# Per-head-half key transposes on 64-row tiles in `Chunk.keys`, with matching evacuation and decay scaling into `kd`

A Trainium2 kernel in Tile, reviewed for correctness before it was run.

## The reference

~~~python
import numpy as np
import jax
import jax.numpy as jnp
def _softmax(x, axis=-1):
    return jax.nn.softmax(x, axis=axis)
def _gelu(x):
    return jax.nn.gelu(x, approximate=True)
def _silu(x):
    return jax.nn.silu(x)
def _sigmoid(x):
    return jax.nn.sigmoid(x)
def _layernorm(x, axis=-1, eps=1e-05):
    m = jnp.mean(x, axis=axis, keepdims=True)
    v = jnp.var(x, axis=axis, keepdims=True)
    return (x - m) / jnp.sqrt(v + eps)
def _scatter_add(tgt, idx, src, axis=0):
    return tgt.at[idx].add(src)
def _segment_sum(src, seg, n):
    return jax.ops.segment_sum(src, seg, n)
kernel_name = 'mk_adaln_d1_jaxref_r4_bb4f68'
def setup_inputs(seed: int=0):
    np.random.seed(seed)
    _w = jnp.asarray
    def _L0_attn_setup():
        import jax, jax.numpy as jnp
        import numpy as np
        B, N, D = (2, 2048, 256)
        H, Dh = (16, 64)
        P = H * Dh
        EPS = 1e-06
        DECAY_BIAS_SHIFT = 2.0
        def _elu_plus_one(x):
            return jax.nn.elu(x) + 1.0
        def _ssd_scan(q, k, v, a, eps):
            qT = jnp.moveaxis(q, 2, 0)
            kT = jnp.moveaxis(k, 2, 0)
            vT = jnp.moveaxis(v, 2, 0)
            aT = jnp.moveaxis(a, 2, 0)
            Bb, Hh, _, Dk = q.shape
            Dv = v.shape[-1]
            S0 = jnp.zeros((Bb, Hh, Dk, Dv), q.dtype)
            z0 = jnp.zeros((Bb, Hh, Dk), q.dtype)
            def step(carry, inp):
                S, z = carry
                qt, kt, vt, at = inp
                S = at[..., None, None] * S + kt[..., :, None] * vt[..., None, :]
                z = at[..., None] * z + kt
                num = jnp.einsum('bhk,bhkv->bhv', qt, S)
                den = jnp.einsum('bhk,bhk->bh', qt, z) + eps
                return ((S, z), num / den[..., None])
            _, outT = jax.lax.scan(step, (S0, z0), (qT, kT, vT, aT))
            return jnp.moveaxis(outT, 0, 2)
        key = jax.random.key(seed)
        ks = jax.random.split(key, 7)
        s_in = 1.0 / np.sqrt(D)
        s_out = 1.0 / np.sqrt(P)
        return {'x': jax.random.normal(ks[0], (B, N, D), jnp.float32), 'Wq': jax.random.normal(ks[1], (D, P), jnp.float32) * s_in, 'Wk': jax.random.normal(ks[2], (D, P), jnp.float32) * s_in, 'Wv': jax.random.normal(ks[3], (D, P), jnp.float32) * s_in, 'Wo': jax.random.normal(ks[4], (P, D), jnp.float32) * s_out, 'Wa': jax.random.normal(ks[5], (D, H), jnp.float32) * s_in, 'ba': jnp.zeros((H,), jnp.float32)}
    _L0_attn_in = _L0_attn_setup()
    def _L0_ffn_setup():
        import jax, jax.numpy as jnp
        import numpy as np
        B, S, D, E, K = (4, 512, 256, 8, 2)
        EPS, W_THRES, TEMP = (0.0001, 0.1, 1.0)
        key = jax.random.key(seed)
        k1, k2, k3, k4, k5 = jax.random.split(key, 5)
        x = jax.random.normal(k1, (B, S, D), dtype=jnp.float32)
        gate_W = jax.random.normal(k2, (D, E), dtype=jnp.float32) * 0.02
        gate_b = jnp.zeros((E,), dtype=jnp.float32)
        expert_W = jax.random.normal(k3, (E, D, D), dtype=jnp.float32) * 0.02
        expert_b = jnp.zeros((E, D), dtype=jnp.float32)
        return {'x': x, 'gate_W': gate_W, 'gate_b': gate_b, 'expert_W': expert_W, 'expert_b': expert_b}
    _L0_ffn_in = _L0_ffn_setup()
    _L0_c = _w((lambda *s: np.random.randn(*s).astype(np.float32) * 0.05)(8, 256))
    _L0_wmod = _w((lambda *s: np.random.randn(*s).astype(np.float32) * 0.05)(256, 6 * 256) * 256 ** (-0.5))
    _d = {'L0_attn_x': _L0_attn_in['x'], 'L0_attn_Wq': _L0_attn_in['Wq'], 'L0_attn_Wk': _L0_attn_in['Wk'], 'L0_attn_Wv': _L0_attn_in['Wv'], 'L0_attn_Wo': _L0_attn_in['Wo'], 'L0_attn_Wa': _L0_attn_in['Wa'], 'L0_attn_ba': _L0_attn_in['ba'], 'L0_ffn_gate_W': _L0_ffn_in['gate_W'], 'L0_ffn_gate_b': _L0_ffn_in['gate_b'], 'L0_ffn_expert_W': _L0_ffn_in['expert_W'], 'L0_ffn_expert_b': _L0_ffn_in['expert_b'], 'L0_c': _L0_c, 'L0_wmod': _L0_wmod}
    _x0 = _d['L0_attn_x']
    _d['L0_attn_x'] = jax.random.normal(jax.random.fold_in(jax.random.key(seed), 1), (8, 2048, 256), dtype=_x0.dtype)
    del _x0
    return _d
def reference(L0_attn_x, L0_attn_Wq, L0_attn_Wk, L0_attn_Wv, L0_attn_Wo, L0_attn_Wa, L0_attn_ba, L0_ffn_gate_W, L0_ffn_gate_b, L0_ffn_expert_W, L0_ffn_expert_b, L0_c, L0_wmod):
    def _L0_attn_ref(x, Wq, Wk, Wv, Wo, Wa, ba):
        import jax, jax.numpy as jnp
        import numpy as np
        B, N, D = (2, 2048, 256)
        H, Dh = (16, 64)
        P = H * Dh
        EPS = 1e-06
        DECAY_BIAS_SHIFT = 2.0
        def _elu_plus_one(x):
            return jax.nn.elu(x) + 1.0
        def _ssd_scan(q, k, v, a, eps):
            qT = jnp.moveaxis(q, 2, 0)
            kT = jnp.moveaxis(k, 2, 0)
            vT = jnp.moveaxis(v, 2, 0)
            aT = jnp.moveaxis(a, 2, 0)
            Bb, Hh, _, Dk = q.shape
            Dv = v.shape[-1]
            S0 = jnp.zeros((Bb, Hh, Dk, Dv), q.dtype)
            z0 = jnp.zeros((Bb, Hh, Dk), q.dtype)
            def step(carry, inp):
                S, z = carry
                qt, kt, vt, at = inp
                S = at[..., None, None] * S + kt[..., :, None] * vt[..., None, :]
                z = at[..., None] * z + kt
                num = jnp.einsum('bhk,bhkv->bhv', qt, S)
                den = jnp.einsum('bhk,bhk->bh', qt, z) + eps
                return ((S, z), num / den[..., None])
            _, outT = jax.lax.scan(step, (S0, z0), (qT, kT, vT, aT))
            return jnp.moveaxis(outT, 0, 2)
        b, n, _ = x.shape
        q = (x @ Wq).reshape(b, n, H, Dh).transpose(0, 2, 1, 3)
        k = (x @ Wk).reshape(b, n, H, Dh).transpose(0, 2, 1, 3)
        v = (x @ Wv).reshape(b, n, H, Dh).transpose(0, 2, 1, 3)
        q = _elu_plus_one(q)
        k = _elu_plus_one(k)
        a = jax.nn.sigmoid(x @ Wa + ba + DECAY_BIAS_SHIFT)
        a = a.transpose(0, 2, 1)
        out = _ssd_scan(q, k, v, a, EPS)
        out = out.transpose(0, 2, 1, 3).reshape(b, n, P)
        return out @ Wo
    def _L0_ffn_ref(x, gate_W, gate_b, expert_W, expert_b):
        import jax, jax.numpy as jnp
        import numpy as np
        B, S, D, E, K = (4, 512, 256, 8, 2)
        EPS, W_THRES, TEMP = (0.0001, 0.1, 1.0)
        scores = jnp.maximum((x @ gate_W + gate_b) / TEMP, EPS)
        p = jax.nn.softmax(scores, axis=-1)
        _, topk_idx = jax.lax.top_k(p, K)
        topk_mask = jax.nn.one_hot(topk_idx, E, dtype=p.dtype).sum(-2) > 0
        w = jnp.maximum(p, W_THRES)
        w_gather = jnp.take_along_axis(w, topk_idx, axis=-1)
        total = jax.lax.stop_gradient(w_gather.sum(-1, keepdims=True))
        w = w / total
        comb = jnp.where(topk_mask, w, jnp.zeros_like(w))
        y = jnp.einsum('bsd,edf->bsef', x, expert_W) + expert_b
        out = jnp.einsum('bsef,bse->bsf', y, comb) / K
        return out
    x = L0_attn_x
    mod = (_silu(L0_c) @ L0_wmod).reshape(L0_c.shape[0], 6, 1, -1)
    sa, ca, ga, sb, cb, gb = (mod[:, 0], mod[:, 1], mod[:, 2], mod[:, 3], mod[:, 4], mod[:, 5])
    ga = (2 * (ga >= 0) - 1) * jnp.maximum(jnp.abs(ga), 0.25)
    gb = (2 * (gb >= 0) - 1) * jnp.maximum(jnp.abs(gb), 0.25)
    h = _layernorm(x, axis=-1) * (1 + ca) + sa
    x = x + ga * _L0_attn_ref(h, L0_attn_Wq, L0_attn_Wk, L0_attn_Wv, L0_attn_Wo, L0_attn_Wa, L0_attn_ba)
    h = _layernorm(x, axis=-1) * (1 + cb) + sb
    x = x + gb * _L0_ffn_ref(h, L0_ffn_gate_W, L0_ffn_gate_b, L0_ffn_expert_W, L0_ffn_expert_b)
    return x
_drawn_inputs = setup_inputs
def setup_inputs(seed=0):
    import zlib
    import numpy as np
    out = dict(_drawn_inputs(seed))
    spreads = {'L0_attn_ba': (0.0, 2.0), 'L0_ffn_gate_b': (0.0, 0.453), 'L0_ffn_expert_b': (0.0, 0.8)}
    factors = {'L0_attn_Wq': 21.962, 'L0_attn_Wk': 7.636, 'L0_attn_Wa': 3.105}
    for name, (base, spread) in spreads.items():
        noise = np.random.default_rng([zlib.crc32(name.encode()), seed]).standard_normal(out[name].shape)
        drawn = base * np.exp(spread * noise) if base else spread * noise
        out[name] = jnp.asarray(drawn.astype(out[name].dtype))
    for name, factor in factors.items():
        out[name] = (out[name] * factor).astype(out[name].dtype)
    return out
~~~

## The kernel before

This version passed the check below.

~~~python
from contextlib import ExitStack
import concourse.bass as bass
import concourse.tile as tile
from concourse import mybir
from concourse.masks import make_identity
from concourse._compat import with_exitstack
F32 = mybir.dt.float32
AF = mybir.ActivationFunctionType
ALU = mybir.AluOpType
AX = mybir.AxisListType
P = 128
C = 128
G = 2
GT = G * C
DH = 64
LN_EPS = 1e-5
ATTN_EPS = 1e-6
DECAY_SHIFT = 2.0
W_MIN = 0.1
SCORE_MIN = 1e-4
TOP_K = 2
@with_exitstack
def adaln_block_kernel(
    ctx: ExitStack,
    tc: tile.TileContext,
    x: bass.AP,
    wq: bass.AP,
    wk: bass.AP,
    wv: bass.AP,
    wo: bass.AP,
    wa: bass.AP,
    ba: bass.AP,
    gate_w: bass.AP,
    gate_b: bass.AP,
    expert_w: bass.AP,
    expert_b: bass.AP,
    c: bass.AP,
    wmod: bass.AP,
    out: bass.AP,
):
    nc = tc.nc
    B, N, D = x.shape
    F = wq.shape[1]
    H = F // DH
    NP = H // 2
    KD = D // P
    E = gate_w.shape[1]
    NG = N // GT
    cpool = ctx.enter_context(tc.tile_pool(name="cpool", bufs=1))
    psum = ctx.enter_context(tc.tile_pool(name="psum", bufs=2, space=bass.MemoryType.PSUM))
    dram = ctx.enter_context(tc.tile_pool(name="dram", bufs=3, space=bass.MemoryType.DRAM))
    def mm_tile(name):
        return psum.tile([P, 512], F32, tag="mm", name=name, bufs=3)
    def sm_tile(name):
        return psum.tile([P, 4, C], F32, tag="sm", name=name, bufs=2)
    def sc_tile(name):
        return psum.tile([P, 4, C], F32, tag="sc", name=name, bufs=3)
    nc.scalar.preload_act_table_set("natural_log_exp_and_others")
    ident = cpool.tile([P, P], F32, tag="ident", name="ident")
    make_identity(nc, ident)
    ones = cpool.tile([P, P], F32, tag="ones", name="ones")
    nc.gpsimd.memset(ones, 1.0)
    sel = cpool.tile([P, 2, 32], F32, tag="sel", name="sel")
    nc.gpsimd.memset(sel, 0.0)
    for u in range(2):
        for q in range(2):
            nc.gpsimd.memset(sel[q * DH : (q + 1) * DH, u, 2 * q + u : 2 * q + u + 1], 1.0)
    firsts = cpool.tile([P, G, E], F32, tag="firsts", name="firsts")
    for e in range(E):
        nc.vector.memset(firsts[:, :, e : e + 1], float(E - e))
    c_sb = cpool.tile([B, D], F32, tag="c_sb", name="c_sb")
    nc.sync.dma_start(out=c_sb, in_=c)
    wgate_sb = cpool.tile([P, KD, 2, D], F32, tag="wgate_sb", name="wgate_sb")
    wmod_v = wmod.rearrange("(k p) (n s d) -> p k n s d", p=P, n=2, d=D)
    for k in range(KD):
        nc.scalar.dma_start(out=wgate_sb[:, k], in_=wmod_v[:, k, :, 2, :])
    def weights(ap, cols, name, eng):
        t = cpool.tile([P, ap.shape[0] // P, cols], F32, tag=name, name=name)
        eng.dma_start(out=t, in_=ap.rearrange("(k p) f -> p k f", p=P))
        return t
    silu = cpool.tile([B, D], F32, tag="silu", name="silu")
    nc.vector.tensor_scalar(silu, c_sb, -80.0, None, ALU.max)
    nc.scalar.activation(silu, silu, AF.Exp, scale=-1.0)
    nc.vector.tensor_scalar(silu, silu, 1.0, None, ALU.add)
    nc.vector.reciprocal(silu, silu)
    nc.vector.tensor_mul(silu, silu, c_sb)
    pt = mm_tile("pt_silu")
    for k in range(KD):
        nc.tensor.transpose(pt[:, k * B : (k + 1) * B], silu[:, k * P : (k + 1) * P], ident[:B, :B])
    siluT = cpool.tile([P, KD, B], F32, tag="siluT", name="siluT")
    nc.vector.tensor_copy(siluT.rearrange("p k b -> p (k b)"), pt[:, : KD * B])
    modT = {}
    with tc.tile_pool(name="early", bufs=1) as early:
        wmod_sb = early.tile([P, KD, 4, D], F32, tag="wmod_sb", name="wmod_sb")
        for n in range(2):
            for k in range(KD):
                nc.scalar.dma_start(
                    out=wmod_sb[:, k, 2 * n : 2 * n + 2, :], in_=wmod_v[:, k, n, 0:2, :]
                )
        pm = mm_tile("pm_mod")
        for n, which in enumerate((0, 1, 3, 4)):
            t = cpool.tile([P, KD, B], F32, tag=f"modT{which}", name=f"modT{which}")
            modT[which] = t
            for half in range(KD):
                col = (n * KD + half) * B
                for k in range(KD):
                    nc.tensor.matmul(
                        pm[:, col : col + B],
                        wmod_sb[:, k, n, half * P : (half + 1) * P],
                        siluT[:, k, :],
                        start=(k == 0),
                        stop=(k == KD - 1),
                    )
            nc.vector.tensor_scalar(
                t.rearrange("p k b -> p (k b)"),
                pm[:, n * KD * B : (n + 1) * KD * B],
                float(n % 2),
                None,
                ALU.add,
            )
    wk2 = ctx.enter_context(tc.tile_pool(name="wk2", bufs=2))
    def load_x(b, g):
        xt = wk2.tile([P, G, D], F32, tag="xt", name=f"xt_{b}_{g}", bufs=4)
        nc.sync.dma_start(
            out=xt, in_=x[b, g * GT : (g + 1) * GT, :].rearrange("(c p) d -> p c d", p=P)
        )
        return xt
    wa_raw = weights(wa, H, "wa_raw", nc.scalar)
    wa_sb = cpool.tile([P, KD, 32], F32, tag="wa_sb", name="wa_sb")
    nc.gpsimd.memset(wa_sb, 0.0)
    bias_a = cpool.tile([G * 32, 1], F32, tag="bias_a", name="bias_a")
    nc.gpsimd.memset(bias_a, 0.0)
    for k in range(KD):
        nc.vector.tensor_copy(
            wa_sb[:, k, :H].rearrange("p (q j) -> p q j", q=2),
            wa_raw[:, k, :].rearrange("p (j q) -> p q j", q=2),
        )
    for r in range(2 * G):
        row = (r // 2) * 32 + (r % 2) * NP
        nc.sync.dma_start(
            out=bias_a[row : row + NP, :],
            in_=ba.rearrange("(j q o) -> q j o", q=2, o=1)[r % 2],
        )
    wq_sb = weights(wq, F, "wq_sb", nc.sync)
    wk_sb = weights(wk, F, "wk_sb", nc.scalar)
    wv_sb = weights(wv, F, "wv_sb", nc.sync)
    wo_sb = weights(wo, D, "wo_sb", nc.scalar)
    gate_sb = weights(gate_w, E, "gate_sb", nc.scalar)
    gateb_sb = cpool.tile([P, E], F32, tag="gateb_sb", name="gateb_sb")
    nc.sync.dma_start(out=gateb_sb, in_=gate_b.partition_broadcast(P))
    ew_sb = cpool.tile([P, KD, E, D], F32, tag="ew_sb", name="ew_sb")
    for k in range(KD):
        (nc.sync, nc.scalar)[k % 2].dma_start(
            out=ew_sb[:, k], in_=expert_w[:, k * P : (k + 1) * P, :].rearrange("e p f -> p e f")
        )
    eb_sb = cpool.tile([E, D], F32, tag="eb_sb", name="eb_sb")
    nc.sync.dma_start(out=eb_sb, in_=expert_b)
    nc.vector.tensor_scalar(bias_a, bias_a, DECAY_SHIFT, None, ALU.add)
    def gates(b):
        col = wk2.tile([P, KD, P], F32, tag="gcol", name=f"gcol_{b}", bufs=1)
        nc.gpsimd.tensor_copy(col, siluT[:, :, b : b + 1].to_broadcast([P, KD, P]))
        pg = mm_tile(f"pg_{b}")
        for n in range(2):
            for k in range(KD):
                nc.tensor.matmul(
                    pg[:, n * D : (n + 1) * D],
                    col[:, k, :],
                    wgate_sb[:, k, n, :],
                    start=(k == 0),
                    stop=(k == KD - 1),
                )
        sign = wk2.tile([P, 2 * D], F32, tag="low", name=f"gsign_{b}")
        nc.vector.tensor_scalar(sign, pg, 0.0, 2.0, ALU.is_ge, ALU.mult)
        ab = wk2.tile([P, 2 * D], F32, tag="low", name=f"gabs_{b}")
        nc.scalar.activation(ab, pg, AF.Abs)
        nc.vector.tensor_scalar(ab, ab, 0.25, None, ALU.max)
        gt = wk2.tile([P, 2 * D], F32, tag="gt", name=f"gt_{b}", bufs=2)
        nc.vector.scalar_tensor_tensor(gt, sign, 1.0, ab, ALU.subtract, ALU.mult)
        nc.vector.tensor_scalar(gt[:, D:], gt[:, D:], 1.0 / TOP_K, None, ALU.mult)
        return gt.rearrange("p (n d) -> p n d", n=2)
    def norm_stats(sides, tag):
        k = len(sides)
        mv = wk2.tile([P, 2 * G, 2], F32, tag="mv", name=f"mv_{tag}")
        for i, xt in enumerate(sides):
            for ch in range(G):
                st = wk2.tile([P, 6], F32, tag="st", name=f"st_{tag}_{i}_{ch}", bufs=4)
                nc.vector.bn_stats(st, xt[:, ch, :])
                nc.vector.bn_aggr(mv[:, i * G + ch, :], st)
        v = wk2.tile([P, 2 * G], F32, tag="lnv", name=f"lnv_{tag}")
        y = wk2.tile([P, 2 * G], F32, tag="lny", name=f"lny_{tag}")
        n = k * G
        nc.vector.tensor_scalar(v[:, :n], mv[:, :n, 1], LN_EPS, None, ALU.add)
        nc.scalar.activation(y[:, :n], v[:, :n], AF.Ln)
        nc.scalar.activation(y[:, :n], y[:, :n], AF.Exp, scale=-0.5)
        return sides, mv, v, y, n
    def norm_rows(stats, tag):
        sides, mv, v, y, n = stats
        t = wk2.tile([P, 2 * G], F32, tag="lnt", name=f"lnt_{tag}")
        nc.vector.tensor_mul(t[:, :n], v[:, :n], y[:, :n])
        nc.vector.tensor_mul(t[:, :n], t[:, :n], y[:, :n])
        nc.vector.tensor_scalar(t[:, :n], t[:, :n], -0.5, 1.5, ALU.mult, ALU.add)
        nc.vector.tensor_mul(y[:, :n], y[:, :n], t[:, :n])
        rows = []
        for i, xt in enumerate(sides):
            rows.append([])
            for ch in range(G):
                r = wk2.tile([P, D], F32, tag="lnn", name=f"lnn_{tag}_{i}_{ch}", bufs=4)
                at = i * G + ch
                nc.vector.tensor_scalar(
                    r, xt[:, ch, :], mv[:, at, 0:1], y[:, at : at + 1], ALU.subtract, ALU.mult
                )
                rows[-1].append(r)
        return rows
    def modulated(rows, b, shift, scale, tag):
        pn = mm_tile(f"pn_{tag}")
        for ch in range(G):
            for half in range(KD):
                nc.tensor.transpose(
                    pn[:, half * GT + ch * C : half * GT + (ch + 1) * C],
                    rows[ch][:, half * P : (half + 1) * P],
                    ident,
                )
        hT = wk2.tile([P, KD, GT], F32, tag=f"hT{shift}", name=f"hT_{tag}")
        for half in range(KD):
            nc.scalar.activation(
                hT[:, half, :],
                pn[:, half * GT : (half + 1) * GT],
                AF.Identity,
                bias=modT[shift][:, half, b : b + 1],
                scale=modT[scale][:, half, b : b + 1],
            )
        return hT
    def project(hT, nm, tag):
        w = wq_sb if nm == "q" else wk_sb
        r = wk2.tile([P, NP, GT], F32, tag=f"{nm}T", name=f"{nm}T_{tag}")
        yield r
        for jj in range(0, NP, 2):
            pp = mm_tile(f"p{nm}_{tag}_{jj}")
            for j in range(2):
                for k in range(KD):
                    nc.tensor.matmul(
                        pp[:, j * GT : (j + 1) * GT],
                        w[:, k, (jj + j) * P : (jj + j + 1) * P],
                        hT[:, k, :],
                        start=(k == 0),
                        stop=(k == KD - 1),
                    )
            low = wk2.tile([P, 2 * GT], F32, tag="low", name=f"low{nm}_{tag}_{jj}", bufs=2)
            high = r[:, jj : jj + 2, :].rearrange("p j t -> p (j t)")
            nc.scalar.activation(low, pp, AF.Relu, scale=-1.0)
            nc.scalar.activation(low, low, AF.Exp, scale=-1.0)
            nc.vector.scalar_tensor_tensor(high, pp, 0.0, low, ALU.max, ALU.add)
            yield
    R2 = G * 32
    def decays(hT, tag):
        pa = mm_tile(f"pa_{tag}")
        for k in range(KD):
            for ch in range(G):
                nc.tensor.matmul(
                    pa[ch * 32 : (ch + 1) * 32, :C],
                    wa_sb[:, k, :],
                    hT[:, k, ch * C : (ch + 1) * C],
                    start=(k == 0),
                    stop=(k == KD - 1),
                )
        y = wk2.tile([R2, C], F32, tag="ay", name=f"ay_{tag}", bufs=1)
        nc.vector.tensor_scalar(y, pa[:R2, :C], bias_a, 0.0, ALU.add, ALU.min)
        e = wk2.tile([R2, C], F32, tag="ae", name=f"ae_{tag}", bufs=1)
        nc.scalar.activation(e, pa[:R2, :C], AF.Abs, bias=bias_a)
        nc.scalar.activation(e, e, AF.Exp, scale=-1.0)
        nc.scalar.activation(e, e, AF.Ln, bias=1.0)
        nc.vector.tensor_sub(e, e, y)
        le = wk2.tile([R2, 2, C], F32, tag="le", name=f"le_{tag}", bufs=2)
        nc.vector.tensor_tensor_scan(le[:, 0, :], ones[:R2, :C], e, 0.0, ALU.mult, ALU.add)
        nc.scalar.activation(le[:, 1, :], le[:, 0, :], AF.Exp, scale=-1.0)
        led = dram.tile([2, R2, C], F32, tag="led", name=f"led_{tag}")
        nc.sync.dma_start(out=led.rearrange("n r t -> r n t"), in_=le)
        left = wk2.tile([R2, C], F32, tag="left", name=f"left_{tag}", bufs=1)
        nc.vector.tensor_scalar(left, le[:, 0, :], le[:, 0, C - 1 : C], None, ALU.subtract)
        nc.scalar.activation(left, left, AF.Exp)
        a = wk2.tile([R2, C], F32, tag="aa", name=f"aa_{tag}", bufs=1)
        nc.scalar.activation(a, e, AF.Exp, scale=-1.0)
        ad = dram.tile([H, G, C], F32, tag="ad", name=f"ad_{tag}")
        for ch in range(G):
            nc.sync.dma_start(out=ad[:, ch, :], in_=a[ch * 32 : ch * 32 + H, :])
        return le, left, led, ad
    def by_token(le, left, tag):
        pc = mm_tile(f"pc_{tag}")
        nc.tensor.transpose(pc[:, :R2], le[:, 0, :], ident[:R2, :R2])
        nc.tensor.transpose(pc[:, R2 : 2 * R2], left, ident[:R2, :R2])
        lt = wk2.tile([P, 2, G, 32], F32, tag="lt", name=f"lt_{tag}")
        nc.vector.tensor_copy(lt.rearrange("p n c r -> p (n c r)"), pc[:, : 2 * R2])
        return lt
    def spread_pairs(dst, src):
        for q in range(2):
            nc.sync.dma_start(
                out=dst[q * DH : (q + 1) * DH],
                in_=src[q * NP : (q + 1) * NP].partition_broadcast(DH),
            )
    def chunk_decays(led, lt, ch, tag):
        dec = wk2.tile([P, H, C], F32, tag="dec", name=f"dec_{tag}", bufs=2)
        nc.sync.dma_start(out=dec, in_=led[0, ch * 32 : ch * 32 + H, :].partition_broadcast(P))
        el = wk2.tile([P, NP, C], F32, tag="el", name=f"el_{tag}", bufs=2)
        spread_pairs(el, led[1, ch * 32 : ch * 32 + H, :])
        yield dec, el
        nc.gpsimd.affine_select(
            out=dec, in_=dec, compare_op=ALU.is_ge, fill=1e30, base=0,
            pattern=[[0, H], [1, C]], channel_multiplier=-1,
        )
        for h in range(H):
            nc.scalar.activation(
                dec[:, h, :], dec[:, h, :], AF.Exp, scale=-1.0, bias=lt[:, 0, ch, h : h + 1]
            )
            if h % 4 == 3:
                yield
    def key_sums(kT, ad, z, tag):
        at = wk2.tile([P, NP, GT], F32, tag="at", name=f"at_{tag}", bufs=1)
        spread_pairs(at, ad.rearrange("h c t -> h (c t)"))
        zz = wk2.tile([P, NP, GT], F32, tag="zz", name=f"zz_{tag}", bufs=1)
        z_new = wk2.tile([P, NP], F32, tag="z", name=f"z_{tag}")
        yield zz, z_new
        for j in range(NP):
            nc.vector.tensor_tensor_scan(
                zz[:, j, :],
                at[:, j, :],
                kT[:, j, :],
                0.0 if z is None else z[:, j : j + 1],
                ALU.mult,
                ALU.add,
            )
            if j % 2:
                nc.vector.tensor_copy(z_new[:, j - 1 : j + 1], zz[:, j - 1 : j + 1, GT - 1])
                yield
    def denominators(qT, zz, tag):
        pd = mm_tile(f"pd_{tag}")
        for u in range(2):
            for g in range(4):
                nc.tensor.matmul(
                    pd[g * 32 : (g + 1) * 32, :GT],
                    sel[:, u, :],
                    zz[:, 2 * g + u, :],
                    start=(u == 0),
                    stop=(u == 1),
                )
        rd = wk2.tile([P, GT], F32, tag="rd", name=f"rd_{tag}", bufs=1)
        nc.vector.tensor_scalar(rd, pd[:, :GT], ATTN_EPS, None, ALU.add)
        nc.vector.reciprocal(rd, rd)
        rdd = dram.tile([P, GT], F32, tag="rdd", name=f"rdd_{tag}")
        nc.sync.dma_start(out=rdd, in_=rd)
        rbs = []
        for ch in range(G):
            rb = wk2.tile([P, NP, C], F32, tag="rb", name=f"rb_{tag}_{ch}", bufs=2)
            for q in range(2):
                for u in range(2):
                    nc.sync.dma_start(
                        out=rb.rearrange("p (g u) t -> p g u t", u=2)[
                            q * DH : (q + 1) * DH, :, u, :
                        ],
                        in_=rdd.rearrange("(g r) t -> r g t", g=4)[
                            2 * q + u, :, ch * C : (ch + 1) * C
                        ].partition_broadcast(DH),
                    )
            rbs.append(rb)
        return rbs
    class Chunk:
        def __init__(self, cur, ch, S, last, gt, tag):
            self.xt, self.hT, self.qT, self.kT, self.lt = (
                cur.xt, cur.hT, cur.qT, cur.kT, cur.lt
            )
            self.dec, self.el = cur.dec_el[ch]
            self.whole, self.rb = cur.whole[ch], cur.rb[ch]
            self.ch, self.S, self.last, self.gt, self.tag = ch, S, last, gt, tag
            self.tok = slice(ch * C, (ch + 1) * C)
            self.oT = wk2.tile([P, NP, C], F32, tag="oT", name=f"oT_{tag}", bufs=1)
        def scores(self, half):
            sc = [sc_tile(f"sc_{self.tag}_{half}_{q}") for q in range(2)]
            for i in range(4):
                for q in range(2):
                    rows = slice(q * DH, (q + 1) * DH)
                    nc.tensor.matmul(
                        sc[q][:, i, :],
                        self.kT[rows, half * 4 + i, self.tok],
                        self.qT[rows, half * 4 + i, self.tok],
                        start=True,
                        stop=True,
                    )
            for q in range(2):
                w4 = self.dec[:, q * NP + half * 4 : q * NP + half * 4 + 4, :]
                nc.vector.tensor_mul(w4, sc[q], w4)
        def keys(self):
            if self.last:
                return
            self.kd = wk2.tile([P, H, DH], F32, tag="kd", name=f"kd_{self.tag}", bufs=1)
            for i in range(2):
                pk = mm_tile(f"pk_{self.tag}_{i}")
                for j in range(4):
                    nc.tensor.transpose(
                        pk[:, j * P : (j + 1) * P], self.kT[:, i * 4 + j, self.tok], ident
                    )
                nc.vector.tensor_mul(
                    self.kd[:, i * 8 : (i + 1) * 8, :].rearrange("p (j q) d -> p j q d", q=2),
                    pk.rearrange("p (j q d) -> p j q d", q=2, d=DH),
                    self.lt[:, 1, self.ch, :H]
                    .rearrange("p (q j) -> p j q", q=2)[:, i * 4 : i * 4 + 4, :]
                    .unsqueeze(3)
                    .to_broadcast([P, 4, 2, DH]),
                )
        def values(self, i):
            if i == 0:
                self.v = wk2.tile([P, F], F32, tag="v", name=f"v_{self.tag}")
            pv = mm_tile(f"pv_{self.tag}_{i}")
            for k in range(KD):
                nc.tensor.matmul(
                    pv,
                    self.hT[:, k, self.tok],
                    wv_sb[:, k, i * 512 : (i + 1) * 512],
                    start=(k == 0),
                    stop=(k == KD - 1),
                )
            nc.scalar.copy(self.v[:, i * 512 : (i + 1) * 512], pv)
        def outputs(self, half):
            po = sm_tile(f"po_{self.tag}_{half}")
            if self.S is not None:
                for i in range(4):
                    for q in range(2):
                        rows = slice(q * DH, (q + 1) * DH)
                        nc.tensor.matmul(
                            po[rows, i, :],
                            self.S[rows, half * 4 + i, :],
                            self.el[rows, half * 4 + i, :],
                            start=(i == 0),
                            stop=False,
                            skip_group_check=True,
                        )
            for i in range(4):
                for q in range(2):
                    j = half * 4 + i
                    h = 2 * j + q
                    nc.tensor.matmul(
                        po[q * DH : (q + 1) * DH, i, :],
                        self.v[:, h * DH : (h + 1) * DH],
                        self.dec[:, q * NP + j, :],
                        start=(self.S is None and i == 0),
                        stop=True,
                        skip_group_check=True,
                    )
            nc.vector.tensor_mul(
                self.oT[:, half * 4 : half * 4 + 4, :],
                po,
                self.rb[:, half * 4 : half * 4 + 4, :],
            )
        def state(self):
            if self.last:
                return None
            S_new = wk2.tile([P, NP, DH], F32, tag="S", name=f"S_{self.tag}")
            if self.S is not None:
                nc.gpsimd.tensor_mul(
                    S_new, self.S, self.whole.unsqueeze(2).to_broadcast([P, NP, DH])
                )
            ps = sm_tile(f"ps_{self.tag}").rearrange("p i t -> p (i t)").rearrange(
                "p (j d) -> p j d", d=DH
            )
            for j in range(NP):
                for q in range(2):
                    h = 2 * j + q
                    nc.tensor.matmul(
                        ps[q * DH : (q + 1) * DH, j, :],
                        self.kd[:, h, :],
                        self.v[:, h * DH : (h + 1) * DH],
                        start=True,
                        stop=True,
                    )
            if self.S is None:
                nc.vector.tensor_copy(S_new, ps)
            else:
                nc.vector.tensor_add(S_new, ps, S_new)
            return S_new
        def project(self):
            pw = mm_tile(f"pw_{self.tag}")
            for j in range(NP):
                nc.tensor.matmul(
                    pw[:, :D], self.oT[:, j, :], wo_sb[:, j, :], start=(j == 0), stop=(j == NP - 1)
                )
            dx = wk2.tile([P, D], F32, tag="dx", name=f"dx_{self.tag}", bufs=1)
            nc.vector.tensor_mul(dx, pw[:, :D], self.gt[:, 0, :])
            nc.gpsimd.tensor_add(self.xt[:, self.ch, :], self.xt[:, self.ch, :], dx)
    def routing(h2T, tag):
        pg = mm_tile(f"pgate_{tag}")
        for ch in range(G):
            for k in range(KD):
                nc.tensor.matmul(
                    pg[:, ch * E : (ch + 1) * E],
                    h2T[:, k, ch * C : (ch + 1) * C],
                    gate_sb[:, k, :],
                    start=(k == 0),
                    stop=(k == KD - 1),
                )
        def small(nm, cols=E):
            return wk2.tile([P, G, cols], F32, tag=f"r{nm}", name=f"r{nm}_{tag}")
        def wide(ap):
            return ap.to_broadcast([P, G, E])
        p, col, mark, taken, picked = (
            small("p"), small("col", 1), small("mark"), small("taken"), small("picked"),
        )
        nc.vector.tensor_add(
            p,
            pg[:, : G * E].rearrange("p (c e) -> p c e", c=G),
            gateb_sb.unsqueeze(1).to_broadcast([P, G, E]),
        )
        nc.vector.tensor_scalar(p, p, SCORE_MIN, None, ALU.max)
        nc.vector.tensor_reduce(col, p, AX.X, ALU.max)
        nc.vector.tensor_sub(p, p, wide(col))
        nc.scalar.activation(p, p, AF.Exp)
        comb = small("comb")
        yield comb
        nc.vector.tensor_reduce(col, p, AX.X, ALU.add)
        nc.vector.reciprocal(col, col)
        nc.vector.tensor_mul(p, p, wide(col))
        for n in range(TOP_K):
            left = p if n == 0 else mark
            if n:
                nc.vector.scalar_tensor_tensor(mark, picked, -2.0, p, ALU.mult, ALU.add)
            nc.vector.tensor_reduce(col, left, AX.X, ALU.max)
            nc.vector.tensor_tensor(mark, left, wide(col), ALU.is_equal)
            nc.vector.tensor_mul(mark, mark, firsts)
            nc.vector.tensor_reduce(col, mark, AX.X, ALU.max)
            one = picked if n == 0 else taken
            nc.vector.tensor_tensor(one, mark, wide(col), ALU.is_equal)
            if n:
                nc.vector.tensor_add(picked, picked, taken)
            yield
        nc.vector.scalar_tensor_tensor(comb, p, W_MIN, picked, ALU.max, ALU.mult)
        nc.vector.tensor_reduce(col, comb, AX.X, ALU.add)
        nc.vector.reciprocal(col, col)
        nc.vector.tensor_mul(comb, comb, wide(col))
        yield
    def experts(xt, h2T, comb, gt, b, g, tag):
        acc = wk2.tile([P, G, D], F32, tag="acc", name=f"acc_{tag}")
        pt = mm_tile(f"pct_{tag}")
        for ch in range(G):
            nc.tensor.transpose(pt[:E, ch * C : (ch + 1) * C], comb[:, ch, :], ident)
        combT = wk2.tile([E, GT], F32, tag="combT", name=f"combT_{tag}")
        nc.vector.tensor_copy(combT, pt[:E, :GT])
        yield
        pb = mm_tile(f"pb_{tag}")
        for ch in range(G):
            nc.tensor.matmul(
                pb[:, ch * D : (ch + 1) * D],
                combT[:, ch * C : (ch + 1) * C],
                eb_sb,
                start=True,
                stop=True,
            )
        nc.scalar.copy(acc.rearrange("p c d -> p (c d)"), pb)
        yield
        for ch in range(G):
            for ee in range(0, E, 2):
                pz = mm_tile(f"pz_{tag}_{ch}_{ee}")
                for k in range(KD):
                    nc.tensor.matmul(
                        pz,
                        h2T[:, k, ch * C : (ch + 1) * C],
                        ew_sb[:, k, ee : ee + 2, :].rearrange("p e f -> p (e f)"),
                        start=(k == 0),
                        stop=(k == KD - 1),
                    )
                for e in range(2):
                    nc.vector.scalar_tensor_tensor(
                        acc[:, ch, :],
                        pz[:, e * D : (e + 1) * D],
                        comb[:, ch, ee + e : ee + e + 1],
                        acc[:, ch, :],
                        ALU.mult,
                        ALU.add,
                    )
                if ee + 2 == E:
                    nc.gpsimd.tensor_mul(acc[:, ch, :], acc[:, ch, :], gt[:, 1, :])
                    nc.gpsimd.tensor_add(xt[:, ch, :], xt[:, ch, :], acc[:, ch, :])
                if ee + 2 == E and ch == G - 1:
                    nc.sync.dma_start(
                        out=out[b, g * GT : (g + 1) * GT, :].rearrange("(c p) d -> p c d", p=P),
                        in_=xt,
                    )
                yield
    class Group:
        def __init__(self, n):
            self.b, self.g = divmod(n, NG)
            self.tag = f"{self.b}_{self.g}"
            self.xt = load_x(self.b, self.g)
            self.dec_el, self.whole, self.rb = [None] * G, [None] * G, [None] * G
            self.last = self.g == NG - 1
    def advance(gen, k=1):
        for _ in range(k):
            if gen is not None:
                next(gen, None)
    def decayed_queries(x, ch):
        if x.g == 0 and ch == 0:
            return
        el = x.dec_el[ch][1]
        x.whole[ch] = wk2.tile([P, NP], F32, tag="whole", name=f"whole_{x.tag}_{ch}", bufs=3)
        nc.gpsimd.tensor_copy(x.whole[ch], el[:, :, C - 1])
        nc.gpsimd.tensor_mul(el, el, x.qT[:, :, ch * C : (ch + 1) * C])
    total = B * NG
    live = {0: Group(0)}
    live[0].gt = gates(0)
    rows = norm_rows(norm_stats([live[0].xt], "first"), "first")
    S = z = None
    with tc.manual_schedule():
        for n in range(-1, total + 1):
            here, ahead, prev = live.get(n), live.get(n + 1), live.pop(n - 1, None)
            if n + 2 < total:
                live[n + 2] = Group(n + 2)
            kp = qp = dk = zk = ex = rt = None
            c0 = c1 = None
            if here:
                if here.g == 0:
                    S = None
                c0 = Chunk(here, 0, S, False, here.gt, f"{here.tag}_0")
                c0.scores(0)
                c0.keys()
            if ahead:
                ahead.hT = modulated(rows[0], ahead.b, 0, 1, f"a{ahead.tag}")
            if here:
                c0.scores(1)
            if prev:
                prev.h2T = modulated(rows[-1], prev.b, 3, 4, f"f{prev.tag}")
            if here:
                c0.values(0)
                c0.values(1)
            if ahead:
                le, left, led, ad = decays(ahead.hT, ahead.tag)
            if prev:
                rt = routing(prev.h2T, prev.tag)
                comb = next(rt)
            if ahead:
                kp = project(ahead.hT, "k", ahead.tag)
                ahead.kT = next(kp)
                zk = key_sums(ahead.kT, ad, None if ahead.g == 0 else z, ahead.tag)
                zz, z = next(zk)
            advance(kp)
            if here:
                c0.outputs(0)
            advance(rt)
            if here:
                c0.outputs(1)
                S = c0.state()
            advance(rt)
            advance(kp)
            if ahead:
                ahead.lt = by_token(le, left, ahead.tag)
                dk = chunk_decays(led, ahead.lt, 0, f"{ahead.tag}_0")
                ahead.dec_el[0] = next(dk)
            advance(rt)
            if here:
                c0.project()
            advance(kp, 2)
            if prev:
                ex = experts(prev.xt, prev.h2T, comb, prev.gt, prev.b, prev.g, prev.tag)
            if here:
                c1 = Chunk(here, 1, S, here.last, here.gt, f"{here.tag}_1")
                c1.scores(0)
                c1.keys()
            advance(ex)
            advance(dk)
            if here:
                c1.scores(1)
            advance(ex)
            if here:
                c1.values(0)
            advance(zk)
            if here:
                c1.values(1)
            advance(dk)
            advance(zk)
            if ahead:
                qp = project(ahead.hT, "q", ahead.tag)
                ahead.qT = next(qp)
            for jj in range(4):
                advance(qp)
                advance(dk, jj % 2)
                if jj >= 2:
                    advance(zk)
                if ahead:
                    nc.gpsimd.tensor_mul(
                        zz[:, 2 * jj : 2 * jj + 2, :],
                        zz[:, 2 * jj : 2 * jj + 2, :],
                        ahead.qT[:, 2 * jj : 2 * jj + 2, :],
                    )
                if here and jj == 1:
                    c1.outputs(0)
                    c1.outputs(1)
                    S = c1.state()
            if ahead:
                decayed_queries(ahead, 0)
                dk = chunk_decays(led, ahead.lt, 1, f"{ahead.tag}_1")
                ahead.dec_el[1] = next(dk)
            if here:
                c1.project()
            advance(ex, 2)
            if n + 2 < total and n + 2 > 0:
                far = live[n + 2]
                far.gt = gates(far.b) if far.g == 0 else live[n + 1].gt
            after = [live[n + 2].xt] if n + 2 < total else []
            if here:
                after.append(here.xt)
            if after:
                stats = norm_stats(after, f"s{n}")
            advance(ex, 2)
            if ahead:
                ahead.rb = denominators(ahead.qT, zz, ahead.tag)
                advance(dk)
            for part in range(4):
                if after and part == 2:
                    rows = norm_rows(stats, f"{n}")
                advance(ex)
                advance(dk)
            if ahead:
                decayed_queries(ahead, 1)
_INS = [
    "L0_attn_x", "L0_attn_Wq", "L0_attn_Wk", "L0_attn_Wv", "L0_attn_Wo", "L0_attn_Wa",
    "L0_attn_ba", "L0_ffn_gate_W", "L0_ffn_gate_b", "L0_ffn_expert_W", "L0_ffn_expert_b",
    "L0_c", "L0_wmod",
]
_OUTS = [((8, 2048, 256), "float32")]
def kernel(**inputs):
    import numpy as _np
    import concourse.bacc as _bacc
    import concourse.tile as _tile
    from concourse import mybir as _mybir
    from concourse.bass_utils import run_bass_kernel_spmd as _run
    nc = _bacc.Bacc("TRN2", target_bir_lowering=False, num_devices=1)
    arrays, args = {}, []
    for name in _INS:
        a = _np.ascontiguousarray(inputs[name])
        arrays[f"in_{name}_dram"] = a
        args.append(
            nc.dram_tensor(
                f"in_{name}_dram", a.shape, _mybir.dt.from_np(a.dtype), kind="ExternalInput"
            ).ap()
        )
    for i, (shape, dtype) in enumerate(_OUTS):
        dt = _mybir.dt.from_np(_np.dtype(dtype))
        args.append(nc.dram_tensor(f"out_{i}_dram", shape, dt, kind="ExternalOutput").ap())
    with _tile.TileContext(nc) as tc:
        adaln_block_kernel(tc, *args)
    r = _run(nc, [arrays], core_ids=[0])
    return r.results[0]["out_0_dram"]
~~~

## The change

The step turns the chunk's keys from feature-major to token-major and scales them by the remaining decay, ready for the state update. Instead of eight 128×128 transposes per chunk, it issues sixteen 64-row transposes that alternate between the two partition halves, so neighbouring transposes use different row groups of the PE array and can overlap. Each half gathers all its heads in its own PSUM bank. One Vector multiply per half then writes that half's heads into the interleaved `kd` layout.

~~~diff
--- before.py
+++ after.py
@@ -390,21 +390,24 @@
         def keys(self):
             if self.last:
                 return
             self.kd = wk2.tile([P, H, DH], F32, tag="kd", name=f"kd_{self.tag}", bufs=1)
-            for i in range(2):
-                pk = mm_tile(f"pk_{self.tag}_{i}")
-                for j in range(4):
+            pk = [mm_tile(f"pk_{self.tag}_{q}") for q in range(2)]
+            for j in range(NP):
+                for q in range(2):
+                    part = slice(q * DH, (q + 1) * DH)
                     nc.tensor.transpose(
-                        pk[:, j * P : (j + 1) * P], self.kT[:, i * 4 + j, self.tok], ident
-                    )
+                        pk[q][:, j * DH : (j + 1) * DH],
+                        self.kT[part, j, self.tok],
+                        ident[part, part],
+                    )
+            for q in range(2):
                 nc.vector.tensor_mul(
-                    self.kd[:, i * 8 : (i + 1) * 8, :].rearrange("p (j q) d -> p j q d", q=2),
-                    pk.rearrange("p (j q d) -> p j q d", q=2, d=DH),
-                    self.lt[:, 1, self.ch, :H]
-                    .rearrange("p (q j) -> p j q", q=2)[:, i * 4 : i * 4 + 4, :]
-                    .unsqueeze(3)
-                    .to_broadcast([P, 4, 2, DH]),
+                    self.kd.rearrange("p (j q) d -> p j q d", q=2)[:, :, q, :],
+                    pk[q].rearrange("p (j d) -> p j d", d=DH),
+                    self.lt[:, 1, self.ch, q * NP : (q + 1) * NP]
+                    .unsqueeze(2)
+                    .to_broadcast([P, NP, DH]),
                 )
         def values(self, i):
             if i == 0:
                 self.v = wk2.tile([P, F], F32, tag="v", name=f"v_{self.tag}")
~~~

## The check

The check is the build for the chip, then a run in the instruction-level simulator with its race detector on. The run must end, and the outputs must be finite and agree with the reference within bounds. The ways it can end:

A. it passes
B. a data race: two accesses to the same memory (SBUF, PSUM or DRAM) that nothing orders, a PSUM bank conflict among them
C. a semaphore race: a wait that different increments can meet, or an increment or clear that is not ordered with a wait and can change what the wait sees
D. deadlock or hang: instructions wait on each other for ever, whether the build finds the cycle, the simulator stops, or the run times out
E. NaN or inf turns up in an output or on the way
F. wrong values: finite, but they differ from the reference by more than the check allows
G. a read of memory that was never written or still holds another tile's data, or an access out of bounds
H. the build refuses the kernel: no space, an operand or instruction that the hardware rules do not allow, or a check of the builder such as low-precision accumulation
I. the chip stops the program with an error

## The review, before the run

**PSUM banks and row tiles.** Transposes with `q=0` read partitions 0–63 and those with `q=1` read 64–127, so neighbouring PE instructions occupy different row tiles. The Trainium skill's PSUM page says that two row tiles writing one bank × quadrant at once collide. Here `pk = [mm_tile(...) for q in range(2)]` gives each half its own tile of 512 fp32, which is exactly one bank. Within a bank all eight writers share a row tile and run in order. `scores` already uses this shape with `sc[q]`.

**Slot count and deadlock.** PSUM holds mm 3 + sm 2 + sc 3 = 8 banks, unchanged. Both `pk` tiles are now live together, because `pk[1]` is first written before `pk[0]` is read. That takes two of the three mm slots.

No suspended generator holds an mm tile. `project` consumes `pp` before its yield, `routing` consumes `pg` before `yield comb`, and `experts` consumes `pt`, `pb` and each `pz` before yielding. `decays`, `by_token`, `gates` and `denominators` evacuate within the call. At both `keys()` calls every older mm tile therefore has its reader earlier in program order, so under `manual_schedule` PE only waits on work already queued. The next mm tile takes the third slot, and later tiles wait for the two multiplies. No cycle.

**Transpose operands.** `self.kT[part, j, self.tok]` is [64, 128], `ident[part, part]` is [64, 64], and the output `pk[q][:, j*DH:(j+1)*DH]` is [128, 64].
- Input and identity start on the same partition, 0 or 64, both legal row tile positions. The output starts at partition 0.
- The diagonal block `ident[64:128, 64:128]` is itself an identity.
- `by_token` already transposes 64 rows with `ident[:R2, :R2]`, and `scores` already runs fp32 matmuls from partition 64. The combination of transpose mode and a start at 64 is the only new element.

**Accumulate bits.** Each transpose writes its own 64 columns once, and nothing accumulates in these banks. Clearing the bank's bits leaves earlier columns' data in place. All 8 × 64 = 512 columns are written before the read.

**Head layout.** `kT` holds head 2j+q at partitions q·64+d, slot j, so `pk[q][t, j*64+d]` is head 2j+q. The destination `self.kd.rearrange("p (j q) d -> p j q d", q=2)[:, :, q, :]` is [128, 8, 64] at index 2j+q. `state` reads `self.kd[:, h, :]` with `h = 2 * j + q`, which agrees.

**Decay factor.** `wa_sb` is packed `p q j`, so rows of `lt` are q·8+j. The slice `q * NP : (q + 1) * NP` selects half q in order j. `.unsqueeze(2).to_broadcast([P, NP, DH])` gives [128, 8, 64], the same factor the old `(q j) -> j q` view produced. Rows 16–31 are never touched.

**Vector operands.** There is one PSUM input and one SBUF input, and an fp32 output in SBUF. All shapes are [128, 8, 64].

**`kd` reuse.** `bufs=1`, and the new tile's first write waits for the previous chunk's `state` matmuls, which precede it on PE. The two strided writes together cover all 16 heads. Both come from the Vector engine in order, so even a bounding-range dependency only makes a reader wait longer.

**Last chunk.** `keys` and `state` both return early on `self.last`, so `kd` is never read unwritten. `c0` always passes `False`.

**Numerics.** The same fp32 elements are transposed and multiplied by the same factors, so values do not change.

**Least trust.** The fp32 transpose from partition 64 with a 64×64 identity deserves the least trust. It depends on the builder deriving the row position for a transpose as it does for a matmul. Nothing in the operand rules forbids it.

Chances: A 0.92, B 0.015, C 0.005, D 0.01, E 0.005, F 0.015, G 0.005, H 0.02, I 0.005.

Forecast: A.

## The result

The version passed the check. It also gave the right result on a Trainium2 chip.

## An earlier try

An earlier version of this change failed with a data race:

~~~text
PsumBankConflict: PSUM bank conflict (core 0): PE WRITE(pn_a0_0_211) and the earlier PE WRITE(pn_a0_0_211) both use PSUM bank 0, partitions 0-31, and nothing orders them: the earlier instruction is PE instruction #23 and engine PE is only synchronized with PE instructions through #22. PSUM collision: two Tensor Engine matmuls from different row tiles (stationary operands at SBUF partitions 0 and 64, tiling mode 64x128) write the same PSUM bank quadrant (partitions 0-127 and 0-127) without ordering. The PE array runs different row tiles of one tiling mode concurrently; on trn2 this is NRT error 1004 (PSUM_COLLISION) at 4 or more fp32 columns per matmul and silently wrong sums at 1-2 columns. Order the two with a semaphore wait, or put them on different banks. (neuron-cc's scheduler fences such pairs, in a pass concourse does not run; Tile serializes the accesses to each PSUM bank.)
[cut]
~~~

From that version to this one:

~~~diff
--- before.py
+++ after.py
@@ -215,14 +215,11 @@
         pn = mm_tile(f"pn_{tag}")
         for ch in range(G):
             for half in range(KD):
-                for u in range(2):
-                    part = slice(u * DH, (u + 1) * DH)
-                    to = half * GT + ch * C + u * DH
-                    nc.tensor.transpose(
-                        pn[:, to : to + DH],
-                        rows[ch][part, half * P : (half + 1) * P],
-                        ident[part, part],
-                    )
+                nc.tensor.transpose(
+                    pn[:, half * GT + ch * C : half * GT + (ch + 1) * C],
+                    rows[ch][:, half * P : (half + 1) * P],
+                    ident,
+                )
         hT = wk2.tile([P, KD, GT], F32, tag=f"hT{shift}", name=f"hT_{tag}")
         for half in range(KD):
             nc.scalar.activation(
@@ -394,23 +391,22 @@
             if self.last:
                 return
             self.kd = wk2.tile([P, H, DH], F32, tag="kd", name=f"kd_{self.tag}", bufs=1)
-            for i in range(2):
-                pk = mm_tile(f"pk_{self.tag}_{i}")
-                for j in range(4):
-                    for q in range(2):
-                        part = slice(q * DH, (q + 1) * DH)
-                        nc.tensor.transpose(
-                            pk[:, (2 * j + q) * DH : (2 * j + q + 1) * DH],
-                            self.kT[part, i * 4 + j, self.tok],
-                            ident[part, part],
-                        )
+            pk = [mm_tile(f"pk_{self.tag}_{q}") for q in range(2)]
+            for j in range(NP):
+                for q in range(2):
+                    part = slice(q * DH, (q + 1) * DH)
+                    nc.tensor.transpose(
+                        pk[q][:, j * DH : (j + 1) * DH],
+                        self.kT[part, j, self.tok],
+                        ident[part, part],
+                    )
+            for q in range(2):
                 nc.vector.tensor_mul(
-                    self.kd[:, i * 8 : (i + 1) * 8, :].rearrange("p (j q) d -> p j q d", q=2),
-                    pk.rearrange("p (j q d) -> p j q d", q=2, d=DH),
-                    self.lt[:, 1, self.ch, :H]
-                    .rearrange("p (q j) -> p j q", q=2)[:, i * 4 : i * 4 + 4, :]
-                    .unsqueeze(3)
-                    .to_broadcast([P, 4, 2, DH]),
+                    self.kd.rearrange("p (j q) d -> p j q d", q=2)[:, :, q, :],
+                    pk[q].rearrange("p (j d) -> p j d", d=DH),
+                    self.lt[:, 1, self.ch, q * NP : (q + 1) * NP]
+                    .unsqueeze(2)
+                    .to_broadcast([P, NP, DH]),
                 )
         def values(self, i):
             if i == 0:
~~~

## Why

**Row tiles and banks decide it.** The earlier try shows what fails. It wrote 64-row transposes from both partition halves into one tile. In `modulated` that was `pn[:, to : to + DH]` with `rows[ch][part, half * P : (half + 1) * P]`. The detector named two writes to `pn_a0_0_211` from "different row tiles (stationary operands at SBUF partitions 0 and 64, tiling mode 64x128)". Both hit the same bank, "and nothing orders them". Disjoint columns did not help, because the conflict is per bank and quadrant, as the Trainium skill's PSUM page also states.

That try's `keys` had the same pattern. `pk[:, (2 * j + q) * DH : (2 * j + q + 1) * DH]` put both values of `q` in one bank of 512 fp32, on all 128 output partitions.

In the passing version `pk = [mm_tile(f"pk_{self.tag}_{q}") for q in range(2)]` makes the bank a function of `q`. Writers from partitions 0–63 go to `pk[0]` and writers from 64–127 go to `pk[1]`. Neighbouring transposes still change row tile, but never within a bank. Inside one bank all eight writes come from one row tile. `modulated` is back to the full 128-row transpose, so no row tiles mix there.

**Slots.** The pair takes two of the three `mm` banks. `pk[1]` is first written before `pk[0]` is read, so at least two slots are needed. Every older `mm` tile has its evacuation earlier in code order than this call. No generator yields between writing such a tile and reading it. With `bufs=1` on that tag the pair could not be live together; that is not run.

**Layout.** Slot `j` of `pk[q]` holds head 2j+q in columns j·64 to j·64+63. The store `self.kd.rearrange("p (j q) d -> p j q d", q=2)[:, :, q, :]` puts it at index 2j+q, where `state` reads `self.kd[:, h, :]` with `h = 2 * j + q`. The factors come from `self.lt[:, 1, self.ch, q * NP : (q + 1) * NP]`, matching the `p q j` packing of `wa_sb`. Indexing the factors by head number instead would scale most heads by another head's decay: finite, wrong values (not run).

**Identity block.** `ident[part, part]` starts at the same partition as `self.kT[part, j, self.tok]`, and a diagonal block of the identity is again an identity. Taking `ident[:DH, :DH]` for both halves would start the two operands of `q=1` on different partitions (not run).

**Reads before writes.** Eight transposes of 64 columns fill all 512 columns of each bank, and the two multiplies fill all 16 heads of `kd`. On the last chunk `keys` and `state` both return early.

**Not settled.** The earlier report is cut and names only `pn`, and the repair changed both places at once. So no run shows the old `pk` pattern failing alone. Two banks in `modulated`, or one bank with a wait between the halves, are not run. No timing is shown, so any gain from overlapping row tiles is open.

## On a chip

Here a Trainium2 run is reported and gave the right result, so fp32 transposes of 64×128 inputs starting at partition 64, with a 64×64 identity, hold on silicon in this kernel. A simulator pass alone would have left that open. The Trainium skill's PSUM page says row-tile collisions raise error 1004, or give silently wrong sums at 1–2 columns; the code avoids them by bank choice rather than by timing.

## The review in hindsight

The forecast was right. The deciding step came first: "Here `pk = [mm_tile(...) for q in range(2)]` gives each half its own tile of 512 fp32, which is exactly one bank. Within a bank all eight writers share a row tile and run in order." That is the property whose absence failed the earlier try.

The comparison with `sc[q]` in `scores` was sound evidence, since that code had already passed with alternating halves and one bank per half.

The place given least trust, whether the builder derives a row position for a transpose from partition 64, is answered by the earlier report. The detector saw such operands at partitions 0 and 64 in tiling mode 64x128. The passing run and the chip result confirm it. Naming it was reasonable, because the version before the change had no transpose starting there. No real flaw stands out.

## What to carry to other kernels

When a full-height transpose or matmul is split into row tiles by partition half, list the PSUM bank and quadrants each half writes. Disjoint columns in one bank and quadrant do not separate the halves; check that the halves write different banks or quadrants, or that a wait on the earlier write's completion or an explicit drain stands between each two that do not. For a matmul split this way the halves are partial sums, so check that they are still added. Then recount the slots of that PSUM tag with the extra tile live, and rework the evacuation's layout and scale factors for the new grouping.
